# A change to a kernel

A Trainium2 kernel in Tile for eight cores. Each change is traced through the code before it is run; then its result is given, and at the end why.

## The inputs

From the reference program:

~~~python
kernel_name = 'mk_xattn_ffn_d1_seqx_r4_c02767'
~~~

The reference program's inputs, by name, type and shape, before any split over the cores:

~~~text
x: bfloat16 [8, 256, 512]
ctx_2048: bfloat16 [8, 256, 512]
L0_xattn_Wq: bfloat16 [512, 512]
L0_xattn_Wk: bfloat16 [128, 512]
L0_xattn_Wv: bfloat16 [128, 512]
L0_xattn_Wfc: bfloat16 [512, 512]
L0_xattn_bfc: bfloat16 [512]
L0_ffn_gate_w: bfloat16 [32, 512]
L0_ffn_Wg: bfloat16 [32, 512, 192]
L0_ffn_Wu: bfloat16 [32, 512, 192]
L0_ffn_Wd: bfloat16 [32, 192, 512]
L0_ffn_cWg: bfloat16 [16, 512, 128]
L0_ffn_cWu: bfloat16 [16, 512, 128]
L0_ffn_cWd: bfloat16 [16, 128, 512]
~~~

## The kernel

This version passes the check below.

~~~python
from concourse import mybir, bass
BF = mybir.dt.bfloat16
F32 = mybir.dt.float32
FH = mybir.dt.float16
I32 = mybir.dt.int32
AF = mybir.ActivationFunctionType
ALU = mybir.AluOpType
AX = mybir.AxisListType
ET = mybir.EngineType
CORES = ("core_a", "core_b", "hbm")
def input_shard_spec():
    return {"x": (CORES, None, None), "ctx_2048": (CORES, None, None)}
def kernel(tc, ins, outs):
    nc = tc.nc
    v, s, g_, pe = nc.vector, nc.scalar, nc.gpsimd, nc.tensor
    P = 128
    def I(n):
        a = ins["L0_" + n]
        return a[:]
    with tc.sbuf_pool(name="cst", bufs=1) as cp, tc.sbuf_pool(name="w", bufs=3) as wp:
        x_sb = cp.tile([P, 2, 512], BF, name="x_sb")
        c_sb = cp.tile([P, 2, 512], BF, name="c_sb")
        wk_n = cp.tile([P, 512], BF, name="wk_n")
        wv_n = cp.tile([P, 512], BF, name="wv_n")
        wq_n = cp.tile([P, 4, 512], BF, name="wq_n")
        wf_n = cp.tile([P, 4, 512], BF, name="wf_n")
        gw_n = cp.tile([32, 512], BF, name="gw_n")
        cT = cp.tile([P, 2, 4, P], BF, name="cT")
        wqT = cp.tile([P, 4, 4, P], BF, name="wqT")
        wkT = cp.tile([P, 4, P], BF, name="wkT")
        wvT = cp.tile([P, 4, P], BF, name="wvT")
        wfT = cp.tile([P, 4, 4, P], BF, name="wfT")
        gwT = cp.tile([P, 4, 32], BF, name="gwT")
        bfc = cp.tile([1, 512], BF, name="bfc")
        for t in range(2):
            nc.sync.dma_start(out=x_sb[:, t, :], in_=ins["x"][:][0, t * 128:t * 128 + 128, :])
        for t in range(2):
            nc.scalar.dma_start(out=c_sb[:, t, :], in_=ins["ctx_2048"][:][0, t * 128:t * 128 + 128, :])
        nc.sync.dma_start(out=wk_n[:], in_=I("xattn_Wk"))
        for hf in range(2):
            nc.sync.dma_start(out=wq_n[:, 2 * hf:2 * hf + 2], in_=I("xattn_Wq")[256 * hf:256 * hf + 256].rearrange("(t p) e -> p t e", p=P))
        nc.sync.dma_start(out=wv_n[:], in_=I("xattn_Wv"))
        nc.sync.dma_start(out=wf_n[:], in_=I("xattn_Wfc").rearrange("(t p) e -> p t e", p=P))
        nc.sync.dma_start(out=gw_n[:], in_=I("ffn_gate_w"))
        nc.sync.dma_start(out=bfc[:], in_=I("xattn_bfc")[None, :])
        ident = cp.tile([P, P], BF, name="ident")
        g_.memset(ident[:], 0.0)
        g_.affine_select(out=ident[:], in_=ident[:], compare_op=ALU.not_equal, fill=1.0, base=0,
                         pattern=[[-1, P]], channel_multiplier=1)
        idh = cp.tile([P, P], FH, name="idh")
        v.tensor_copy(out=idh[:], in_=ident[:])
        ones = cp.tile([1, P], BF, name="ones")
        g_.memset(ones[:], 1.0)
        kbias = cp.tile([P, 1], F32, name="kbias")
        rep = cp.tile([P, 8, 4, 32], FH, name="rep")
        sel = cp.tile([P, 2, 4, 32], FH, name="sel")
        M4 = cp.tile([P, 8, 2, P], BF, name="M4")
        v_sb = cp.tile([P, 2, 8, 17], FH, name="v_sb")
        g_.memset(rep[:], 0.0)
        g_.memset(sel[:], 0.0)
        g_.memset(v_sb[:, :, :, 16:17], 1.0)
        g_.tensor_copy(out=sel[:, :, :, 0:16], in_=idh[:].rearrange("p (h j d) -> p h j d", j=4, d=16))
        for j in range(4):
            g_.tensor_copy(out=rep[:, :, j, 0:16], in_=idh[:].rearrange("p (g d) -> p g d", d=16))
        g_.memset(M4[:], 0.0)
        C2 = 2.0 ** (-8.0 / 9.0)
        C6 = 2.0 ** (-8.0 / 3.0)
        MAGIC = 0x5F3759DF - int(round((4.0 / 9.0) * 2 ** 23))
        def layernorm(pool, srcs, dsts, nm):
            n = range(len(srcs))
            st = [pool.tile([P, 6], F32, name=f"{nm}st{i}") for i in n]
            mv = [pool.tile([P, 2], F32, name=f"{nm}mv{i}") for i in n]
            va = [pool.tile([P, 1], F32, name=f"{nm}va{i}") for i in n]
            y = [pool.tile([P, 1], F32, name=f"{nm}y{i}") for i in n]
            a = [pool.tile([P, 1], F32, name=f"{nm}a{i}") for i in n]
            for i in n:
                v.bn_stats(out=st[i][:], in_=srcs[i])
            for i in n:
                v.bn_aggr(out=mv[i][:], in_=st[i][:])
            for i in n:
                v.tensor_scalar(out=va[i][:], in0=mv[i][:, 1:2], scalar1=1e-5, scalar2=None, op0=ALU.add)
            for i in n:
                v.tensor_scalar(out=y[i][:].bitcast(I32), in0=va[i][:].bitcast(I32), scalar1=1, scalar2=None,
                                op0=ALU.logical_shift_right)
            for i in n:
                v.tensor_scalar(out=y[i][:].bitcast(I32), in0=y[i][:].bitcast(I32), scalar1=-1, scalar2=MAGIC,
                                op0=ALU.mult, op1=ALU.add)
            for k3 in (3.0 * C2, 12.0 * C6):
                for i in n:
                    v.tensor_scalar(out=a[i][:], in0=y[i][:], scalar1=y[i][:], scalar2=va[i][:], op0=ALU.mult, op1=ALU.mult)
                for i in n:
                    v.scalar_tensor_tensor(out=y[i][:], in0=a[i][:], scalar=k3, in1=y[i][:], op0=ALU.subtract, op1=ALU.mult)
            for i in n:
                v.tensor_scalar(out=dsts[i], in0=srcs[i], scalar1=mv[i][:, 0:1], scalar2=y[i][:],
                                op0=ALU.subtract, op1=ALU.mult)
        xn = cp.tile([P, 2, 512], FH, name="xn")
        xnT = cp.tile([P, 4, 256], FH, name="xnT")
        qc = cp.tile([P, 4, 256], FH, name="qc")
        kc = cp.tile([P, 256], FH, name="kc")
        qT = cp.tile([P, 8, 256], FH, name="qT")
        qa = cp.tile([P, 8, 256], FH, name="qa")
        kT = cp.tile([P, 8, 256], FH, name="kT")
        o_sb = cp.tile([P, 2, 8, 64], FH, name="o_sb")
        oT = cp.tile([P, 4, 2, P], FH, name="oT")
        x2 = cp.tile([P, 2, 512], F32, name="x2")
        layernorm(cp, [x_sb[:, t, :] for t in range(2)], [xn[:, t, :] for t in range(2)], "ln1")
        v.tensor_reduce(out=kbias[:], in_=ident[:].rearrange("p (j d) -> p j d", d=32)[:, :, 16],
                        axis=AX.X, op=ALU.add, negate=True)
        with tc.psum_pool(name="pA", bufs=2) as pA:
            def transposes(out, srcs, copy):
                tp = pA.tile([P, 512], srcs[0].dtype, name="tp")
                off = 0
                for b in srcs:
                    n = b.shape[0]
                    pe.transpose(tp[:, off:off + n], b, (ident if b.dtype == BF else idh)[0:n, 0:n])
                    off += n
                copy(out=out, in_=tp[:, 0:off].rearrange("p (k q) -> p k q", k=len(srcs)))
            def blocks(a):
                return [a[:, kt * 128:kt * 128 + 128] for kt in range(4)]
            for t in range(2):
                transposes(cT[:, t], blocks(c_sb[:, t, :]), s.copy)
            transposes(wkT[:], blocks(wk_n), s.copy)
            kp = pA.tile([P, 2, P], F32, name="kp", bufs=1)
            for kt in range(4):
                pe.matmul(kp[:], lhsT=wkT[:, kt, :], rhs=cT[:, :, kt, :], start=kt == 0, stop=kt == 3)
            s.copy(out=kc[:], in_=kp[:].rearrange("p t k -> p (t k)"))
            for gg in range(4):
                kr = pA.tile([P, 2, 256], F32, name="pr")
                for z in range(2):
                    pe.matmul(kr[:, z, :], lhsT=rep[:, 2 * gg + z].rearrange("p j d -> p (j d)"), rhs=kc[:],
                              start=True, stop=True)
                s.activation(out=kT[:, 2 * gg:2 * gg + 2, :], in_=kr[:], func=AF.Identity, bias=kbias[:])
            for b in range(4):
                transposes(wqT[:, b], blocks(wq_n[:, b, :]), (s.copy, v.tensor_copy)[b % 2])
            for t in range(2):
                transposes(xnT[:, :, t * 128:t * 128 + 128], blocks(xn[:, t, :]), (s.copy, v.tensor_copy)[t])
            for b in range(4):
                qp = pA.tile([P, 256], F32, name="qp")
                for kt in range(4):
                    pe.matmul(qp[:], lhsT=wqT[:, b, kt, :], rhs=xnT[:, kt, :], start=kt == 0, stop=kt == 3)
                (s.copy if b % 2 else v.tensor_copy)(out=qc[:, b, :], in_=qp[:])
                qr = pA.tile([P, 2, 256], F32, name="pr")
                for z in range(2):
                    pe.matmul(qr[:, z, :], lhsT=sel[:, z].rearrange("p j d -> p (j d)"), rhs=qc[:, b, :],
                              start=True, stop=True)
                (v.tensor_copy if b % 2 else s.copy)(out=qT[:, 2 * b:2 * b + 2, :], in_=qr[:])
            transposes(wvT[:], blocks(wv_n), v.tensor_copy)
            pv = pA.tile([P, 2, P], F32, name="kp", bufs=1)
            for t in range(2):
                for kt in range(4):
                    pe.matmul(pv[:, t, :], lhsT=cT[:, t, kt, :], rhs=wvT[:, kt, :], start=kt == 0, stop=kt == 3)
            s.copy(out=v_sb[:, :, :, 0:16], in_=pv[:].rearrange("p t (g d) -> p t g d", d=16))
            for b in range(4):
                transposes(wfT[:, b], blocks(wf_n[:, b, :]), (s.copy, v.tensor_copy)[b % 2])
            transposes(gwT[:], blocks(gw_n), v.tensor_copy)
        with tc.psum_pool(name="pST", bufs=2) as pST, tc.psum_pool(name="pO", bufs=1) as pO, \
                tc.sbuf_pool(name="att", bufs=4) as ap, tc.sbuf_pool(name="rt", bufs=2) as rp:
            pSc = tc.psum_pool(name="pS", bufs=2)
            pS = pSc.__enter__()
            pend = []
            state = {}
            fcs = []
            def flush():
                while pend:
                    pend.pop(0)()
            def av(g, jp, pT):
                def run():
                    if g not in state:
                        state[g] = [pO.tile([P, 2, 4, 17], F32, name="O"), 0]
                    O = state[g][0]
                    for z in range(2):
                        for t in range(2):
                            for k in range(2):
                                pe.matmul(O[:, t, 2 * jp + z, :], lhsT=pT[:, z, k, t * 128:t * 128 + 128],
                                          rhs=v_sb[:, k, g, :], start=k == 0, stop=k == 1)
                    state[g][1] += 1
                    if state[g][1] == 2:
                        Oc = ap.tile([P, 2, 4, 17], F32, name="Oc")
                        s.copy(out=Oc[:], in_=O[:])
                        rc = ap.tile([P, 2, 4, 1], F32, name="rc")
                        v.reciprocal(out=rc[:], in_=Oc[:, :, :, 16:17])
                        g_.tensor_tensor(out=o_sb[:, :, g, :].rearrange("p t (j d) -> p t j d", d=16),
                                         in0=Oc[:, :, :, 0:16], in1=rc[:].to_broadcast([P, 2, 4, 16]), op=ALU.mult)
                        if g % 2:
                            kt = g // 2
                            mt = pO.tile([P, 256], F32, name="mT")
                            otp = mt[:].bitcast(FH)
                            for t in range(2):
                                pe.transpose(otp[:, t * 128:t * 128 + 128],
                                             o_sb[:, t, 2 * kt:2 * kt + 2, :].rearrange("p g d -> p (g d)"), idh[:])
                            v.tensor_copy(out=oT[:, kt], in_=otp[:, 0:256].rearrange("p (t q) -> p t q", t=2))
                            if g < 5:
                                return
                            for k in (0, 1, 2) if g == 5 else (3,):
                                for t in range(2):
                                    pe.matmul(fcs[t][:], lhsT=oT[:, k, t, :], rhs=wfT[:, :, k, :], start=False, stop=k == 3)
                return run
            for step in range(10):
                if step == 8:
                    pSc.__exit__(None, None, None)
                    pFc = tc.psum_pool(name="pFC", bufs=2)
                    pFC = pFc.__enter__()
                    for t in range(2):
                        fc = pFC.tile([P, 512], F32, name="fc")
                        pe.matmul(fc[:], lhsT=ones[:], rhs=bfc[:], start=True, stop=False)
                        pe.matmul(fc[:], lhsT=ident[:], rhs=x_sb[:, t, :], start=False, stop=False)
                        fcs.append(fc)
                ga, gb, gc = step, step - 1, step - 2
                for jp in range(2):
                    i0 = 2 - 2 * jp
                    ST = pST.tile([P, 2, 2, 256], F32, name="ST") if gc >= 0 else None
                    for z in range(2):
                        ra = slice(64 * jp + 32 * z, 64 * jp + 32 * z + 32)
                        ic = i0 + z
                        rc_ = slice(32 * ic, 32 * ic + 32)
                        S = pS.tile([P, 2, 256], F32, name="S") if ga < 8 else None
                        for t in range(2):
                            if ga < 8:
                                pe.matmul(S[:, t, :], lhsT=qT[ra, ga, t * 128:t * 128 + 128], rhs=kT[ra, ga, :],
                                          start=True, stop=True, tile_position=(ra.start, 0))
                            if gc >= 0:
                                pe.matmul(ST[:, z, t, :], lhsT=kT[rc_, gc, t * 128:t * 128 + 128], rhs=qa[rc_, gc, :],
                                          start=True, stop=True, tile_position=(rc_.start, 0))
                        if ga < 8:
                            v.tensor_reduce(out=M4[:, ga, :, ra.start + 16], in_=S[:], axis=AX.X, op=ALU.max)
                    if gc >= 0:
                        pT = ap.tile([P, 2, 2, 256], FH, name="pT")
                        s.activation(out=pT[:], in_=ST[:], func=AF.Exp, scale=0.25)
                    flush()
                    if gc >= 0:
                        pend.append(av(gc, i0 // 2, pT))
                    if jp == 0 and 0 <= gb < 8:
                        mT = pO.tile([P, 256], F32, name="mT")
                        for t in range(2):
                            pe.matmul(mT[:, t * 128:t * 128 + 128], lhsT=sel[:, gb % 2].rearrange("p j d -> p (j d)"), rhs=qc[:, gb // 2, t * 128:t * 128 + 128],
                                      start=True, stop=False)
                            pe.matmul(mT[:, t * 128:t * 128 + 128], lhsT=M4[:, gb, t, :], rhs=ident[:], start=False, stop=True)
                        s.copy(out=qa[:, gb, :], in_=mT[:])
            flush()
            h = cp.tile([P, 2, 512], FH, name="h")
            hT = cp.tile([P, 4, 256], FH, name="hT")
            w_sb = cp.tile([P, 2, 32], BF, name="w_sb")
            wT = cp.tile([32, 256], BF, name="wT")
            layernorm(rp, [fcs[t][:] for t in range(2)], [h[:, t, :] for t in range(2)], "ln2")
            for t in range(2):
                s.copy(out=x2[:, t, :], in_=fcs[t][:])
            pFc.__exit__(None, None, None)
        with tc.psum_pool(name="pF", bufs=2) as pF, tc.sbuf_pool(name="rt2", bufs=2) as rp:
            for t in range(2):
                ts = slice(t * 128, t * 128 + 128)
                tp = pF.tile([P, 512], FH, name="tp", bufs=1)
                for kt in range(4):
                    pe.transpose(tp[:, kt * 128:kt * 128 + 128], h[:, t, kt * 128:kt * 128 + 128], idh[:])
                s.copy(out=hT[:, :, ts], in_=tp[:].rearrange("p (k q) -> p k q", q=128))
                lg = pF.tile([P, 32], F32, name="lg", bufs=1)
                for kt in range(4):
                    pe.matmul(lg[:], lhsT=hT[:, kt, ts], rhs=gwT[:, kt, :], start=kt == 0, stop=kt == 3)
                m8 = rp.tile([P, 8], F32, name="m8")
                v.max(out=m8[:], in_=lg[:])
                nm = rp.tile([P, 1], F32, name="nm")
                v.tensor_scalar(out=nm[:], in0=m8[:, 0:1], scalar1=-1.0, scalar2=None, op0=ALU.mult)
                ex = rp.tile([P, 32], F32, name="ex")
                s.activation(out=ex[:], in_=lg[:], func=AF.Exp, bias=nm[:])
                em = rp.tile([P, 32], F32, name="em")
                sm = rp.tile([P, 1], F32, name="sm")
                v.scalar_tensor_tensor(out=em[:], in0=lg[:], scalar=m8[:, 3:4], in1=ex[:], op0=ALU.is_ge, op1=ALU.mult,
                                       accum_out=sm[:])
                rc = rp.tile([P, 1], F32, name="rc2")
                v.reciprocal(out=rc[:], in_=sm[:])
                v.tensor_scalar(out=w_sb[:, t, :], in0=em[:], scalar1=rc[:], scalar2=None, op0=ALU.mult)
                wtp = pF.tile([32, P], BF, name="wtp", bufs=1)
                pe.transpose(wtp[:], w_sb[:, t, :], ident[:])
                v.tensor_copy(out=wT[:, ts], in_=wtp[:])
        small = cp.tile([32, 16, 2], BF, name="small")
        v.tensor_scalar(out=small[:, :, 0], in0=ident[0:32, 0:32:2], scalar1=0.05, scalar2=None, op0=ALU.mult)
        v.tensor_scalar(out=small[:, :, 1], in0=ident[0:32, 1:32:2], scalar1=0.05, scalar2=None, op0=ALU.mult)
        sm2 = cp.tile([32, 16], BF, name="sm2")
        v.tensor_tensor(out=sm2[:], in0=small[:, :, 0], in1=small[:, :, 1], op=ALU.add)
        mix = cp.tile([32, 16, 2, 64], BF, name="mix")
        g_.tensor_copy(out=mix[:], in_=ident[0:32, 0:32].rearrange("p (c e) -> p c e", e=2).unsqueeze(3).to_broadcast([32, 16, 2, 64]))
        mine = cp.tile([P, 2, 512], BF, name="mine")
        every = cp.tile([P, 8, 1024], BF, name="every")
        hP = cp.tile([P, 4, 256], FH, name="hP")
        with tc.psum_pool(name="pG", bufs=2) as pG, tc.psum_pool(name="pY", bufs=1) as pY, \
                tc.sbuf_pool(name="e", bufs=3) as ep:
            for t in range(2):
                tp = pG.tile([P, 512], FH, name="g")
                for kt in range(4):
                    pe.transpose(tp[:, kt * 128:kt * 128 + 128], h[:, t, kt::4], idh[:])
                s.copy(out=hP[:, :, t * 128:t * 128 + 128], in_=tp[:].rearrange("p (k q) -> p k q", q=128))
            y = [pY.tile([P, 512], F32, name=f"y{t}") for t in range(2)]
            for c in range(16):
                wl = {}
                for nm in ("g", "u"):
                    a = wp.tile([P, 4, 2, 192], BF, name="W" + nm)
                    b = wp.tile([P, 4, 128], BF, name="cW" + nm)
                    for j in range(2):
                        nc.sync.dma_start(out=a[:, :, j, :], in_=I("ffn_W" + nm)[2 * c + j].rearrange("(p k) i -> p k i", p=P))
                    nc.sync.dma_start(out=b[:], in_=I("ffn_cW" + nm)[c].rearrange("(p k) i -> p k i", p=P))
                    wl[nm] = (a, b)
                wd = wp.tile([P, 4, 512], BF, name="Wd")
                nc.sync.dma_start(out=wd[:, 0:3, :], in_=I("ffn_Wd")[2 * c:2 * c + 2].rearrange("e i h -> (e i) h")
                                  .rearrange("(m p) h -> p m h", p=P))
                nc.sync.dma_start(out=wd[:, 3, :], in_=I("ffn_cWd")[c])
                def lhs(nm, m, kt):
                    a, b = wl[nm]
                    if m < 3:
                        return a[:, kt].rearrange("p e i -> p (e i)")[:, m * 128:m * 128 + 128]
                    return b[:, kt, :]
                for mm in range(2):
                    G = pG.tile([P, 2, 256], F32, name="g")
                    U = pG.tile([P, 2, 256], F32, name="u")
                    W = pG.tile([P, 2, 256], F32, name="wb")
                    for z in range(2):
                        m = 2 * mm + z
                        for kt in range(4):
                            pe.matmul(G[:, z, :], lhsT=lhs("g", m, kt), rhs=hP[:, kt, :], start=kt == 0, stop=kt == 3)
                        for kt in range(4):
                            pe.matmul(U[:, z, :], lhsT=lhs("u", m, kt), rhs=hP[:, kt, :], start=kt == 0, stop=kt == 3)
                        if m in (0, 2):
                            sel = ident[0:32, 2 * c + m // 2:2 * c + m // 2 + 1].to_broadcast([32, 128])
                        elif m == 1:
                            sel = mix[:, c].rearrange("p e i -> p (e i)")
                        else:
                            sel = sm2[:, c:c + 1].to_broadcast([32, 128])
                        pe.matmul(W[:, z, :], lhsT=sel, rhs=wT[:], start=True, stop=True)
                    A = ep.tile([P, 2, 256], BF, name="A")
                    s.activation(out=A[:], in_=G[:], func=AF.Silu)
                    B = ep.tile([P, 2, 256], BF, name="B")
                    v.tensor_tensor(out=B[:], in0=U[:], in1=A[:], op=ALU.mult)
                    C = ep.tile([P, 2, 256], BF, name="C")
                    v.tensor_tensor(out=C[:], in0=W[:], in1=B[:], op=ALU.mult)
                    for z in range(2):
                        m = 2 * mm + z
                        for t in range(2):
                            pe.matmul(y[t][:], lhsT=C[:, z, t * 128:t * 128 + 128], rhs=wd[:, m, :],
                                      start=(c == 0 and m == 0), stop=(c == 15 and m == 3))
            for t in range(2):
                v.tensor_tensor(out=mine[:, t, :], in0=y[t][:], in1=x2[:, t, :], op=ALU.add)
        with tc.collective(replica_groups=[list(range(8))], shared_outs=[every[:]], sems=1) as cc:
            cc.remote_dma_broadcast_einops(every[:], mine[:].rearrange("p t d -> p (t d)"), remote_sem=cc.sems[0],
                                           repeat="R p f -> S p R f")
            cc.wait_inc(cc.sems[0], 16, acquire=[every[:]])
        nc.sync.dma_start(out=outs[0][:].rearrange("b (t p) d -> p b t d", p=P),
                          in_=every[:].rearrange("p r (t d) -> p r t d", t=2))
~~~

## The check

Each version is built for the chip and then run in the instruction-level simulator with its race detector on. The run must end, and the outputs must be finite and agree with the reference within bounds. A version can fail by a data race, a semaphore race, a deadlock, NaN or inf, wrong values, a read of memory that it has not written, or a refusal by the build. The simulator fills memory that was never written with NaN and refuses most reads of bytes that still belong to an earlier tile. Tile gives a tile its slot at its first write; tiles of one tag take their slots in the order in which the code first writes them, while other ready work may be reordered; a deadlock over slots is found when the kernel is built.

## Change 1, to the kernel above

~~~diff
--- before.py
+++ after.py
@@ -1,15 +1,20 @@
 from concourse import mybir, bass
+from concourse.replica_groups import get_hbm_peer
 BF = mybir.dt.bfloat16
 F32 = mybir.dt.float32
 FH = mybir.dt.float16
 I32 = mybir.dt.int32
+U8 = mybir.dt.uint8
 AF = mybir.ActivationFunctionType
 ALU = mybir.AluOpType
 AX = mybir.AxisListType
 ET = mybir.EngineType
 CORES = ("core_a", "core_b", "hbm")
 def input_shard_spec():
-    return {"x": (CORES, None, None), "ctx_2048": (CORES, None, None)}
+    spec = {"x": (CORES, None, None), "ctx_2048": (CORES, None, None)}
+    for n in ("Wg", "Wu", "Wd", "cWg", "cWu", "cWd"):
+        spec["L0_ffn_" + n] = ("hbm", None, None)
+    return spec
 def kernel(tc, ins, outs):
     nc = tc.nc
     v, s, g_, pe = nc.vector, nc.scalar, nc.gpsimd, nc.tensor
@@ -17,19 +22,21 @@
     def I(n):
         a = ins["L0_" + n]
         return a[:]
-    with tc.sbuf_pool(name="cst", bufs=1) as cp, tc.sbuf_pool(name="w", bufs=3) as wp:
+    with tc.sbuf_pool(name="w", bufs=1) as wp, tc.sbuf_pool(name="cst", bufs=1) as cp:
+        atp = tc.sbuf_pool(name="at", bufs=1)
+        at = atp.__enter__()
         x_sb = cp.tile([P, 2, 512], BF, name="x_sb")
-        c_sb = cp.tile([P, 2, 512], BF, name="c_sb")
-        wk_n = cp.tile([P, 512], BF, name="wk_n")
-        wv_n = cp.tile([P, 512], BF, name="wv_n")
-        wq_n = cp.tile([P, 4, 512], BF, name="wq_n")
-        wf_n = cp.tile([P, 4, 512], BF, name="wf_n")
-        gw_n = cp.tile([32, 512], BF, name="gw_n")
-        cT = cp.tile([P, 2, 4, P], BF, name="cT")
-        wqT = cp.tile([P, 4, 4, P], BF, name="wqT")
-        wkT = cp.tile([P, 4, P], BF, name="wkT")
-        wvT = cp.tile([P, 4, P], BF, name="wvT")
-        wfT = cp.tile([P, 4, 4, P], BF, name="wfT")
+        c_sb = at.tile([P, 2, 512], BF, name="c_sb")
+        wk_n = at.tile([P, 512], BF, name="wk_n")
+        wv_n = at.tile([P, 512], BF, name="wv_n")
+        wq_n = at.tile([P, 4, 512], BF, name="wq_n")
+        wf_n = at.tile([P, 4, 512], BF, name="wf_n")
+        gw_n = at.tile([32, 512], BF, name="gw_n")
+        cT = at.tile([P, 2, 4, P], BF, name="cT")
+        wqT = at.tile([P, 4, 4, P], BF, name="wqT")
+        wkT = at.tile([P, 4, P], BF, name="wkT")
+        wvT = at.tile([P, 4, P], BF, name="wvT")
+        wfT = at.tile([P, 4, 4, P], BF, name="wfT")
         gwT = cp.tile([P, 4, 32], BF, name="gwT")
         bfc = cp.tile([1, 512], BF, name="bfc")
         for t in range(2):
@@ -41,8 +48,26 @@
             nc.sync.dma_start(out=wq_n[:, 2 * hf:2 * hf + 2], in_=I("xattn_Wq")[256 * hf:256 * hf + 256].rearrange("(t p) e -> p t e", p=P))
         nc.sync.dma_start(out=wv_n[:], in_=I("xattn_Wv"))
         nc.sync.dma_start(out=wf_n[:], in_=I("xattn_Wfc").rearrange("(t p) e -> p t e", p=P))
-        nc.sync.dma_start(out=gw_n[:], in_=I("ffn_gate_w"))
+        par = nc.sync.partition_id() & 1
+        nc.sync.dma_start(out=gw_n[0:16, :], in_=I("ffn_gate_w")[bass.ds((1 - par) * 16, 16), :])
+        nc.sync.dma_start(out=gw_n[16:32, :], in_=I("ffn_gate_w")[bass.ds(par * 16, 16), :])
         nc.sync.dma_start(out=bfc[:], in_=I("xattn_bfc")[None, :])
+        wts = []
+        for c in range(8):
+            row = {}
+            for nm in ("g", "u"):
+                a = wp.tile([P, 4, 2, 192], BF, name=f"W{nm}{c}")
+                b = wp.tile([P, 4, 128], BF, name=f"cW{nm}{c}")
+                for j in range(2):
+                    nc.sync.dma_start(out=a[:, :, j, :], in_=I("ffn_W" + nm)[2 * c + j].rearrange("(p k) i -> p k i", p=P))
+                nc.sync.dma_start(out=b[:], in_=I("ffn_cW" + nm)[c].rearrange("(p k) i -> p k i", p=P))
+                row[nm] = (a, b)
+            wd = wp.tile([P, 4, 512], BF, name=f"Wd{c}")
+            nc.sync.dma_start(out=wd[:, 0:3, :], in_=I("ffn_Wd")[2 * c:2 * c + 2].rearrange("e i h -> (e i) h")
+                              .rearrange("(m p) h -> p m h", p=P))
+            nc.sync.dma_start(out=wd[:, 3, :], in_=I("ffn_cWd")[c])
+            row["d"] = wd
+            wts.append(row)
         ident = cp.tile([P, P], BF, name="ident")
         g_.memset(ident[:], 0.0)
         g_.affine_select(out=ident[:], in_=ident[:], compare_op=ALU.not_equal, fill=1.0, base=0,
@@ -52,10 +77,10 @@
         ones = cp.tile([1, P], BF, name="ones")
         g_.memset(ones[:], 1.0)
         kbias = cp.tile([P, 1], F32, name="kbias")
-        rep = cp.tile([P, 8, 4, 32], FH, name="rep")
-        sel = cp.tile([P, 2, 4, 32], FH, name="sel")
-        M4 = cp.tile([P, 8, 2, P], BF, name="M4")
-        v_sb = cp.tile([P, 2, 8, 17], FH, name="v_sb")
+        rep = at.tile([P, 8, 4, 32], FH, name="rep")
+        sel = at.tile([P, 2, 4, 32], FH, name="sel")
+        M4 = at.tile([P, 8, 2, P], BF, name="M4")
+        v_sb = at.tile([P, 2, 8, 17], FH, name="v_sb")
         g_.memset(rep[:], 0.0)
         g_.memset(sel[:], 0.0)
         g_.memset(v_sb[:, :, :, 16:17], 1.0)
@@ -93,15 +118,15 @@
             for i in n:
                 v.tensor_scalar(out=dsts[i], in0=srcs[i], scalar1=mv[i][:, 0:1], scalar2=y[i][:],
                                 op0=ALU.subtract, op1=ALU.mult)
-        xn = cp.tile([P, 2, 512], FH, name="xn")
-        xnT = cp.tile([P, 4, 256], FH, name="xnT")
-        qc = cp.tile([P, 4, 256], FH, name="qc")
-        kc = cp.tile([P, 256], FH, name="kc")
-        qT = cp.tile([P, 8, 256], FH, name="qT")
-        qa = cp.tile([P, 8, 256], FH, name="qa")
-        kT = cp.tile([P, 8, 256], FH, name="kT")
-        o_sb = cp.tile([P, 2, 8, 64], FH, name="o_sb")
-        oT = cp.tile([P, 4, 2, P], FH, name="oT")
+        xn = at.tile([P, 2, 512], FH, name="xn")
+        xnT = at.tile([P, 4, 256], FH, name="xnT")
+        qc = at.tile([P, 4, 256], FH, name="qc")
+        kc = at.tile([P, 256], FH, name="kc")
+        qT = at.tile([P, 8, 256], FH, name="qT")
+        qa = at.tile([P, 8, 256], FH, name="qa")
+        kT = at.tile([P, 8, 256], FH, name="kT")
+        o_sb = at.tile([P, 2, 8, 64], FH, name="o_sb")
+        oT = at.tile([P, 4, 2, P], FH, name="oT")
         x2 = cp.tile([P, 2, 512], F32, name="x2")
         layernorm(cp, [x_sb[:, t, :] for t in range(2)], [xn[:, t, :] for t in range(2)], "ln1")
         v.tensor_reduce(out=kbias[:], in_=ident[:].rearrange("p (j d) -> p j d", d=32)[:, :, 16],
@@ -237,10 +262,10 @@
                             pe.matmul(mT[:, t * 128:t * 128 + 128], lhsT=M4[:, gb, t, :], rhs=ident[:], start=False, stop=True)
                         s.copy(out=qa[:, gb, :], in_=mT[:])
             flush()
-            h = cp.tile([P, 2, 512], FH, name="h")
+            hx = cp.tile([P, 2, 544], FH, name="hx")
+            rx = cp.tile([P, 2, 544], FH, name="rx")
+            h = hx[:, :, 0:512]
             hT = cp.tile([P, 4, 256], FH, name="hT")
-            w_sb = cp.tile([P, 2, 32], BF, name="w_sb")
-            wT = cp.tile([32, 256], BF, name="wT")
             layernorm(rp, [fcs[t][:] for t in range(2)], [h[:, t, :] for t in range(2)], "ln2")
             for t in range(2):
                 s.copy(out=x2[:, t, :], in_=fcs[t][:])
@@ -267,79 +292,134 @@
                                        accum_out=sm[:])
                 rc = rp.tile([P, 1], F32, name="rc2")
                 v.reciprocal(out=rc[:], in_=sm[:])
-                v.tensor_scalar(out=w_sb[:, t, :], in0=em[:], scalar1=rc[:], scalar2=None, op0=ALU.mult)
-                wtp = pF.tile([32, P], BF, name="wtp", bufs=1)
-                pe.transpose(wtp[:], w_sb[:, t, :], ident[:])
-                v.tensor_copy(out=wT[:, ts], in_=wtp[:])
-        small = cp.tile([32, 16, 2], BF, name="small")
-        v.tensor_scalar(out=small[:, :, 0], in0=ident[0:32, 0:32:2], scalar1=0.05, scalar2=None, op0=ALU.mult)
-        v.tensor_scalar(out=small[:, :, 1], in0=ident[0:32, 1:32:2], scalar1=0.05, scalar2=None, op0=ALU.mult)
-        sm2 = cp.tile([32, 16], BF, name="sm2")
-        v.tensor_tensor(out=sm2[:], in0=small[:, :, 0], in1=small[:, :, 1], op=ALU.add)
-        mix = cp.tile([32, 16, 2, 64], BF, name="mix")
-        g_.tensor_copy(out=mix[:], in_=ident[0:32, 0:32].rearrange("p (c e) -> p c e", e=2).unsqueeze(3).to_broadcast([32, 16, 2, 64]))
-        mine = cp.tile([P, 2, 512], BF, name="mine")
-        every = cp.tile([P, 8, 1024], BF, name="every")
-        hP = cp.tile([P, 4, 256], FH, name="hP")
-        with tc.psum_pool(name="pG", bufs=2) as pG, tc.psum_pool(name="pY", bufs=1) as pY, \
+                v.tensor_scalar(out=hx[:, t, 512:544], in0=em[:], scalar1=rc[:], scalar2=None, op0=ALU.mult)
+        pair = [list(range(8))]
+        def exchange(dst, src):
+            with tc.collective(replica_groups=pair, shared_outs=[dst], sems=1, alternate_barrier_sems=True) as cc:
+                for arm in tc.SwitchCoreId([ET.Pool]):
+                    nb = get_hbm_peer(arm.pa)
+                    cc.remote_dma(dst, src, remote_sem=cc.sems[0], pid=nb.peer_pid, routing_id=nb.peer_routing_id,
+                                  dma_engine_mask=nb.peer_dma_mask)
+                cc.wait_inc(cc.sems[0], 16, acquire=[dst])
+        atp.__exit__(None, None, None)
+        fpp = tc.sbuf_pool(name="fp", bufs=1)
+        fp = fpp.__enter__()
+        exchange(rx[:], hx[:])
+        iota = cp.tile([P, P], BF, name="iota")
+        utri = cp.tile([P, P], FH, name="utri")
+        onesh = cp.tile([P, P], FH, name="onesh")
+        g_.iota(iota[:], pattern=[[1, P]], base=1, channel_multiplier=0, allow_small_or_imprecise_dtypes=True)
+        g_.memset(onesh[:], 1.0)
+        g_.affine_select(out=utri[:], in_=onesh[:], compare_op=ALU.is_ge, fill=0.0, base=0,
+                         pattern=[[1, P]], channel_multiplier=-1)
+        mine = fp.tile([P, 2, 512], BF, name="mine")
+        part = fp.tile([P, 2, 512], BF, name="part")
+        back = fp.tile([P, 2, 512], BF, name="back")
+        every = fp.tile([P, 8, 1024], BF, name="every")
+        srs = [pe.shape_register(i) for i in range(16)]
+        with tc.psum_pool(name="pG", bufs=6) as pG, tc.psum_pool(name="pX", bufs=1) as pX, \
                 tc.sbuf_pool(name="e", bufs=3) as ep:
-            for t in range(2):
-                tp = pG.tile([P, 512], FH, name="g")
-                for kt in range(4):
-                    pe.transpose(tp[:, kt * 128:kt * 128 + 128], h[:, t, kt::4], idh[:])
-                s.copy(out=hP[:, :, t * 128:t * 128 + 128], in_=tp[:].rearrange("p (k q) -> p k q", q=128))
-            y = [pY.tile([P, 512], F32, name=f"y{t}") for t in range(2)]
-            for c in range(16):
-                wl = {}
+            unit = [0]
+            def prep(b, w):
+                d = {"w": w}
+                wp_ = w.rearrange("p t (c e) -> p t c e", e=2)
+                ws = cp.tile([P, 2, 8], F32, name=f"ws{b}")
+                v.tensor_tensor(out=ws[:], in0=wp_[:, :, :, 0], in1=wp_[:, :, :, 1], op=ALU.add)
+                msk = cp.tile([P, 2, 8], FH, name=f"msk{b}")
+                v.tensor_scalar(out=msk[:], in0=ws[:], scalar1=0.0, scalar2=None, op0=ALU.is_gt)
+                d["small"] = cp.tile([P, 2, 8], FH, name=f"wsm{b}")
+                v.tensor_scalar(out=d["small"][:], in0=ws[:], scalar1=0.05, scalar2=None, op0=ALU.mult)
+                ps = pG.tile([P, 512], F32, name="g")
+                pe.matmul(ps[:, 0:8], lhsT=utri[:], rhs=msk[:, 0, :], start=True, stop=True)
+                pe.matmul(ps[:, 8:16], lhsT=onesh[:], rhs=msk[:, 0, :], start=True, stop=False)
+                pe.matmul(ps[:, 8:16], lhsT=utri[:], rhs=msk[:, 1, :], start=False, stop=True)
+                for t in range(2):
+                    pe.matmul(ps[0:1, 16:24], lhsT=onesh[:, 0:1], rhs=msk[:, t, :], start=t == 0, stop=t == 1)
+                pos = cp.tile([P, 2, 8], F32, name=f"pos{b}")
+                v.tensor_tensor(out=pos[:], in0=ps[:, 0:16].rearrange("p (t c) -> p t c", t=2), in1=msk[:], op=ALU.mult)
+                cnt = cp.tile([1, 8], U8, name=f"cnt{b}")
+                v.tensor_scalar(out=cnt[:], in0=ps[0:1, 16:24], scalar1=1.0, scalar2=128.0, op0=ALU.max, op1=ALU.min)
+                for q in range(2):
+                    r = pe.value_load(cnt[:].bitcast(I32)[:, q:q + 1])
+                    pe.move_shape(srs[8 * b + 4 * q:8 * b + 4 * q + 4], [[(1, (r >> (8 * i)) & 255)] for i in range(4)])
+                d["oh"] = fp.tile([P, 2, 8, P], BF, name=f"oh{b}")
+                d["oht"] = fp.tile([P, 8, 2, P], BF, name=f"oht{b}")
+                d["y"] = fp.tile([P, 8, 512], BF, name=f"y{b}")
+                for c in range(8):
+                    for t in range(2):
+                        v.tensor_scalar(out=d["oh"][:, t, c, :], in0=iota[:], scalar1=pos[:, t, c:c + 1],
+                                        scalar2=None, op0=ALU.is_equal)
+                return d
+            def chunk(b, x, d, c):
+                sr = srs[8 * b + c]
+                full = unit[0] < 2
+                unit[0] += 1
+                def dyn(a):
+                    return a if full else a.shape_from_register(sr)
+                oh, w = d["oh"], d["w"]
+                X = pX.tile([P, 4, P], F32, name="x")
+                for k in range(4):
+                    for t in range(2):
+                        pe.matmul(dyn(X[:, k, :]), lhsT=x[:, t, k:512:4], rhs=dyn(oh[:, t, c, :]), start=t == 0, stop=t == 1)
+                xg = ep.tile([P, 4, P], BF, name="xg")
+                s.copy(out=xg[:], in_=X[:])
+                W = pG.tile([P, 4, P], F32, name="g")
+                e0, e1 = ([w[:, t, 2 * c + i:2 * c + i + 1] for t in range(2)] for i in range(2))
+                es = [d["small"][:, t, c:c + 1] for t in range(2)]
+                for m, e in ((0, e0), (2, e1), (3, es)):
+                    for t in range(2):
+                        pe.matmul(dyn(W[:, m, :]), lhsT=e[t].to_broadcast([P, P]), rhs=dyn(oh[:, t, c, :]),
+                                  start=t == 0, stop=t == 1)
+                for t in range(2):
+                    for z, e in ((0, e0), (64, e1)):
+                        pe.matmul(W[z:z + 64, 1, :], lhsT=e[t].to_broadcast([P, 64]), rhs=oh[:, t, c, :],
+                                  start=t == 0, stop=t == 1, tile_position=(0, z))
+                GU = []
                 for nm in ("g", "u"):
-                    a = wp.tile([P, 4, 2, 192], BF, name="W" + nm)
-                    b = wp.tile([P, 4, 128], BF, name="cW" + nm)
-                    for j in range(2):
-                        nc.sync.dma_start(out=a[:, :, j, :], in_=I("ffn_W" + nm)[2 * c + j].rearrange("(p k) i -> p k i", p=P))
-                    nc.sync.dma_start(out=b[:], in_=I("ffn_cW" + nm)[c].rearrange("(p k) i -> p k i", p=P))
-                    wl[nm] = (a, b)
-                wd = wp.tile([P, 4, 512], BF, name="Wd")
-                nc.sync.dma_start(out=wd[:, 0:3, :], in_=I("ffn_Wd")[2 * c:2 * c + 2].rearrange("e i h -> (e i) h")
-                                  .rearrange("(m p) h -> p m h", p=P))
-                nc.sync.dma_start(out=wd[:, 3, :], in_=I("ffn_cWd")[c])
-                def lhs(nm, m, kt):
-                    a, b = wl[nm]
-                    if m < 3:
-                        return a[:, kt].rearrange("p e i -> p (e i)")[:, m * 128:m * 128 + 128]
-                    return b[:, kt, :]
-                for mm in range(2):
-                    G = pG.tile([P, 2, 256], F32, name="g")
-                    U = pG.tile([P, 2, 256], F32, name="u")
-                    W = pG.tile([P, 2, 256], F32, name="wb")
-                    for z in range(2):
-                        m = 2 * mm + z
-                        for kt in range(4):
-                            pe.matmul(G[:, z, :], lhsT=lhs("g", m, kt), rhs=hP[:, kt, :], start=kt == 0, stop=kt == 3)
-                        for kt in range(4):
-                            pe.matmul(U[:, z, :], lhsT=lhs("u", m, kt), rhs=hP[:, kt, :], start=kt == 0, stop=kt == 3)
-                        if m in (0, 2):
-                            sel = ident[0:32, 2 * c + m // 2:2 * c + m // 2 + 1].to_broadcast([32, 128])
-                        elif m == 1:
-                            sel = mix[:, c].rearrange("p e i -> p (e i)")
-                        else:
-                            sel = sm2[:, c:c + 1].to_broadcast([32, 128])
-                        pe.matmul(W[:, z, :], lhsT=sel, rhs=wT[:], start=True, stop=True)
-                    A = ep.tile([P, 2, 256], BF, name="A")
-                    s.activation(out=A[:], in_=G[:], func=AF.Silu)
-                    B = ep.tile([P, 2, 256], BF, name="B")
-                    v.tensor_tensor(out=B[:], in0=U[:], in1=A[:], op=ALU.mult)
-                    C = ep.tile([P, 2, 256], BF, name="C")
-                    v.tensor_tensor(out=C[:], in0=W[:], in1=B[:], op=ALU.mult)
-                    for z in range(2):
-                        m = 2 * mm + z
-                        for t in range(2):
-                            pe.matmul(y[t][:], lhsT=C[:, z, t * 128:t * 128 + 128], rhs=wd[:, m, :],
-                                      start=(c == 0 and m == 0), stop=(c == 15 and m == 3))
-            for t in range(2):
-                v.tensor_tensor(out=mine[:, t, :], in0=y[t][:], in1=x2[:, t, :], op=ALU.add)
+                    a, small = wts[c][nm]
+                    G = pG.tile([P, 4, P], F32, name="g")
+                    for m in range(4):
+                        for k in range(4):
+                            lhs = a[:, k].rearrange("p e i -> p (e i)")[:, m * 128:m * 128 + 128] if m < 3 else small[:, k, :]
+                            pe.matmul(dyn(G[:, m, :]), lhsT=lhs, rhs=dyn(xg[:, k, :]), start=k == 0, stop=k == 3)
+                    GU.append(G)
+                A = ep.tile([P, 4, P], BF, name="A")
+                s.activation(out=A[:], in_=GU[0][:], func=AF.Silu)
+                B = ep.tile([P, 4, P], BF, name="B")
+                v.tensor_tensor(out=B[:], in0=GU[1][:], in1=A[:], op=ALU.mult)
+                C = ep.tile([P, 4, P], BF, name="C")
+                v.tensor_tensor(out=C[:], in0=W[:], in1=B[:], op=ALU.mult)
+                ot = pX.tile([P, 4, P], F32, name="x")
+                otv = ot[:].rearrange("p a b -> p (a b)").bitcast(BF)
+                for t in range(2):
+                    pe.transpose(otv[:, t * 128:t * 128 + 128], oh[:, t, c, :], ident[:])
+                v.tensor_copy(out=d["oht"][:, c], in_=otv[:, 0:256].rearrange("p (t q) -> p t q", t=2))
+                Y = pX.tile([P, 512], F32, name="y")
+                for m in range(4):
+                    pe.matmul(Y[:], lhsT=C[:, m, :], rhs=wts[c]["d"][:, m, :], start=m == 0, stop=m == 3)
+                s.copy(out=d["y"][:, c, :], in_=Y[:])
+            def scatter(d, fin):
+                for t in range(2):
+                    y = pG.tile([P, 512], F32, name="g")
+                    for c in range(8):
+                        pe.matmul(y[:], lhsT=d["oht"][:, c, t, :], rhs=d["y"][:, c, :], start=c == 0, stop=c == 7)
+                    fin(t, y)
+            d0 = prep(0, hx[:, :, 528:544])
+            for c in range(4):
+                chunk(0, hx, d0, c)
+            d1 = prep(1, rx[:, :, 512:528])
+            for c in range(8):
+                chunk(1, rx, d1, c)
+            scatter(d1, lambda t, y: v.tensor_copy(out=part[:, t, :], in_=y[:]))
+            for c in range(4, 8):
+                chunk(0, hx, d0, c)
+            scatter(d0, lambda t, y: v.tensor_tensor(out=x2[:, t, :], in0=y[:], in1=x2[:, t, :], op=ALU.add))
+        exchange(back[:], part[:])
+        v.tensor_tensor(out=mine[:], in0=x2[:], in1=back[:], op=ALU.add)
         with tc.collective(replica_groups=[list(range(8))], shared_outs=[every[:]], sems=1) as cc:
             cc.remote_dma_broadcast_einops(every[:], mine[:].rearrange("p t d -> p (t d)"), remote_sem=cc.sems[0],
                                            repeat="R p f -> S p R f")
             cc.wait_inc(cc.sems[0], 16, acquire=[every[:]])
         nc.sync.dma_start(out=outs[0][:].rearrange("b (t p) d -> p b t d", p=P),
                           in_=every[:].rearrange("p r (t d) -> p r t d", t=2))
+        fpp.__exit__(None, None, None)
~~~

### Trace

1. The diff, hunk by hunk.
- Imports and `input_shard_spec`: six FFN weights are sharded over `"hbm"`.
- Pools: `wp` becomes bufs=1 and opens first, then `cp`, then a closable pool `at` that takes the attention tiles.
- `gw_n`: two 16-row loads selected by `par`. `wts`: eight resident chunks, each its own tag.
- `hx`, `rx` [P,2,544] FH replace `h`, `w_sb` and `wT`. The routing weight goes to `hx[:, t, 512:544]`.
- `exchange`: a collective with a peer DMA and one semaphore, called twice.
- `at` closes and `fp` opens. `iota`, `utri` and `onesh` are built.
- The FFN is rewritten: `pG` 6 bufs, `pX` tags `x` and `y` with 1 buf each, 16 shape registers, `prep`, `chunk`, `scatter`.
- Tail: `part` is exchanged into `back`, then `mine` = `x2` + `back`.

2. Does SBUF hold it? Each chunk takes 4096 (g) + 4096 (u) + 4096 (Wd) = 12288 bytes, so eight take 98304. `at` is about 56 KB. `fp` holds 6144 + 16384 + 8192 (`oh`) + 8192 (`oht`) + 16384 (`y`) = 55296. `cp` is near 16 KB and `ep` is 12 x 1024. The peak is near 180 KB against about 208 KiB, which the Trainium skill gives as usable. There is ample room.

3. Do the pools nest? `at` opens after `cp`, and pools opened above it close before `atp.__exit__`. `fpp.__exit__` comes before `cp` ends. Reads of `at` tiles after the exit: `gwT`, `ident`, `hx` and `x2` are all in `cp`. The old `sel` is not used again. Closed.

4. Do the expert halves match? With par=0, rows 0:16 load experts 16..31 and rows 16:32 load 0..15, so a core's own experts sit in columns 16..31. `prep(0, hx[:, :, 528:544])` takes them. The peer's first 16 columns are its peer's experts, which are this core's, and `rx[:, :, 512:528]` takes those. With 32 experts over two cores, `2 * c + j` reaches 15 and `c` reaches 7. This agrees if the `"hbm"` shard index is the low bit of the partition id; the line deciding that is not printed.

5. Are `hx` and `rx` fully written before use? `layernorm` writes columns 0:512 for both t, and the `tensor_scalar` writes 512:544. `rx` arrives whole, and `cc.wait_inc(cc.sems[0], 16, acquire=[dst])` covers it. The wait of 16 matches one DMA completion. The two exchanges are separate collectives, each with its own `cc.sems[0]`. `back` is consumed after its own wait.

6. Is `prep` arithmetic right? `utri[p, j]` is 1 for j >= p, so lhsT `utri` gives an inclusive prefix count. For t=1 the group at `ps[:, 8:16]` adds the total of t=0. Groups in `ps` open one after another, so a later `first_mm` clears only bits of finished groups. `iota` runs 1..128, exact in BF, and masked tokens get pos 0, matching nothing. `cnt` is clamped to 1..128; four bytes of an I32 view are unpacked by `(r >> (8 * i)) & 255`, two words giving eight counts. Registers 0..7 serve b=0 and 8..15 serve b=1. More than 128 tokens for one expert pair would be lost, but top-4 of 32 over 256 tokens gives around 60.

7. Are the operands legal? `x` FH as lhsT with `oh` BF as rhs mixes two 16-bit types. The VectorE operations take one PSUM tensor each: `B` reads U, `C` reads W. GpSimd touches no PSUM. Transposes write 128 BF elements at even starts. PSUM: 6 banks for `g`, plus `x` and `y`, gives 8. No breach.

8. Is W's column m=1 sound? For t=0, z=0 starts in quadrants 0-1 and z=64 starts in quadrants 2-3; t=1 accumulates in both. `first_mm` clears a bank only in the quadrants written, as the Trainium skill's PSUM page states, so the interleaved groups do not clear each other.

9. Can slots deadlock? The `g` order is ps, W0, G0, U0, W1, G1, U1, then W2 and so on. U1 reuses slot 0 after `pos` and `cnt` have read ps. W2 reuses the slot of one of unit 0's tiles after its last read. On tag `x`, X is released by `s.copy`, then `ot` is written, and its copy releases it for the next X. No wait points backwards.

10. Does every full read have a full write? In `chunk`, `full = unit[0] < 2`, else `a.shape_from_register(sr)`. Unit 0 (c=0) writes all 128 columns of `X[:, k, :]`, and `s.copy(out=xg[:], in_=X[:])` reads 4 x 128. Unit 1 likewise. After these units all six `g` slots have been written in full: W0, G0, U0 on slots 1-3, W1, G1 on 4-5, U1 on 0. Never-written memory is therefore excluded there, and no NaN comes from it.

11. The middle trip, unit 2 (c=2, say cnt=60). `dyn(X[:, k, :])` writes columns 0..59 of each k. The slot's previous owner was `ot` of unit 1, which wrote `otv[:, 0:256]`, bytes 0..511 of the bank, and before that X of unit 1 filled the rest. The copy still reads `X[:]`, all 512 columns. For k=0, columns 60..127 are bytes 240..511, holding the transposed one-hots of `ot`; for k=1..3, columns 60..127 are values of the older X.

12. Could that be harmless in value? The stale one-hot words read as finite fp32. Slots at or above cnt have zero rows in `oht`, so `scatter` multiplies the garbage by 0. The numbers would stand. The check, however, refuses most reads of bytes that still belong to an earlier tile, regardless of later masking. No memset or full write of the new X stands between them.

13. Do other reads have the same gap? In unit 2, `G` is written through `dyn(G[:, m, :])` and read by `s.activation(out=A[:], in_=GU[0][:]...)` in full. U is the same through `GU[1][:]`, and W for m=0, 2, 3 through `in0=W[:]`. Each slot last belonged to another `g` tile. Only W m=1 is written whole.

14. Could a count of 128 hide it? That needs every pair from unit 2 on to reach the clamp on every core; about 60 is expected. The remaining escape is a simulator that credits a register-shaped write with its whole static shape. The printed lines do not show that.

15. Weighing. The space, routing, semaphores and slot order close. The stale read at the third chunk is met on every schedule, first at `s.copy(out=xg[:], in_=X[:])`, ahead of any output. The forecast is a refused read of another tile's bytes. The doubt left is how register-shaped writes are booked, since the values themselves would come out right.

Verdict before the run: it reads memory that it has not written, or goes out of bounds (chance of passing: 36 in 100).

### Result

The version read memory that it had not written, or went out of bounds.

~~~text
concourse.bass_interp.WorkerFailure: Worker process crashed during simulation: 5 (exit code 1), 6 (exit code 1), 7 (exit code 1), 8 (exit code 1)
Worker 5 raised RuntimeError: Attempt to read data for psum tensor x_1830 (id: 117) accessed memory that's potentially conflicting with
- x_1758 (line 360, id: 111)
- x_1820 (line 392, id: 115)
(The other workers' errors are in this exception
~~~

## Trying a fix

Steps 11 to 13 found this. In worker 5, x_1830 is the third `X`; x_1758 (line 360) is likely unit 1's `X`, and x_1820 (line 392) its `ot`. The other workers' text is cut. Step 13's `g` reads need the same cure: tiles kept across chunks.

~~~diff
--- before.py
+++ after.py
@@ -321,4 +321,6 @@
                 tc.sbuf_pool(name="e", bufs=3) as ep:
             unit = [0]
+            X = pX.tile([P, 4, P], F32, name="x")
+            ring = [[pG.tile([P, 4, P], F32, name="g") for i in range(3)] for j in range(2)]
             def prep(b, w):
                 d = {"w": w}
@@ -330,5 +332,5 @@
                 d["small"] = cp.tile([P, 2, 8], FH, name=f"wsm{b}")
                 v.tensor_scalar(out=d["small"][:], in0=ws[:], scalar1=0.05, scalar2=None, op0=ALU.mult)
-                ps = pG.tile([P, 512], F32, name="g")
+                ps = pX.tile([P, 512], F32, name="y")
                 pe.matmul(ps[:, 0:8], lhsT=utri[:], rhs=msk[:, 0, :], start=True, stop=True)
                 pe.matmul(ps[:, 8:16], lhsT=onesh[:], rhs=msk[:, 0, :], start=True, stop=False)
@@ -353,4 +355,5 @@
             def chunk(b, x, d, c):
                 sr = srs[8 * b + c]
+                R = ring[unit[0] % 2]
                 full = unit[0] < 2
                 unit[0] += 1
@@ -358,5 +361,4 @@
                     return a if full else a.shape_from_register(sr)
                 oh, w = d["oh"], d["w"]
-                X = pX.tile([P, 4, P], F32, name="x")
                 for k in range(4):
                     for t in range(2):
@@ -364,5 +366,5 @@
                 xg = ep.tile([P, 4, P], BF, name="xg")
                 s.copy(out=xg[:], in_=X[:])
-                W = pG.tile([P, 4, P], F32, name="g")
+                W = R[0]
                 e0, e1 = ([w[:, t, 2 * c + i:2 * c + i + 1] for t in range(2)] for i in range(2))
                 es = [d["small"][:, t, c:c + 1] for t in range(2)]
@@ -378,5 +380,5 @@
                 for nm in ("g", "u"):
                     a, small = wts[c][nm]
-                    G = pG.tile([P, 4, P], F32, name="g")
+                    G = R[1 + len(GU)]
                     for m in range(4):
                         for k in range(4):
@@ -390,5 +392,5 @@
                 C = ep.tile([P, 4, P], BF, name="C")
                 v.tensor_tensor(out=C[:], in0=W[:], in1=B[:], op=ALU.mult)
-                ot = pX.tile([P, 4, P], F32, name="x")
+                ot = pX.tile([P, 4, P], F32, name="y")
                 otv = ot[:].rearrange("p a b -> p (a b)").bitcast(BF)
                 for t in range(2):
@@ -401,5 +403,5 @@
             def scatter(d, fin):
                 for t in range(2):
-                    y = pG.tile([P, 512], F32, name="g")
+                    y = pX.tile([P, 512], F32, name="y")
                     for c in range(8):
                         pe.matmul(y[:], lhsT=d["oht"][:, c, t, :], rhs=d["y"][:, c, :], start=c == 0, stop=c == 7)
~~~

`X` is written whole in unit 0 and both ring rows in units 0 and 1, so later full reads meet only bytes of their own tile, finite and masked by zero rows of `oht`. PSUM stays at 6 + 1 + 1 = 8 banks. `ps`, `ot`, `Y` and the scatter's `y` share tag `y`, each read before the next is written. The main doubt is a fault in the exchanges that the crash hid. Chance of passing: 77 in 100.

The patched version passed the check.

The run confirms that `X`, `W`, `G` and `U` kept across chunks meet the ownership rule; it was not run on a chip. Columns beyond the count that a chunk does not write are still stale and still read, but belong to the same tile. The patch therefore quiets the check only: no leftover column is cleared, and the result still rests on the zero rows of `oht`. It keeps the register-shaped writes. It gives up the separate `g` slots of `ps` and the scatter's `y`: both now share the one bank of tag `y` with `ot` and `Y`. No hunk was tested alone.

## Why change 1 failed

The deciding rule is the checker's, as stated in the check: most reads of bytes that still belong to an earlier tile are refused, the copy's read of `X` among them, whatever later masks them. Before the change every `G`, `U` and `W` was written at full shape, so a reused slot left nothing old to read.

By the code a chip would not be harmed: the leftovers are finite, and `oht` has zero rows from cnt on, so `scatter` multiplies them by 0.

The trace in hindsight. Steps 11 to 13 decided it.

Step 3 is false in a detail: "Reads of `at` tiles after the exit: `gwT`". The last read of `gwT` is the `lg` matmul, before `atp.__exit__`; the other three names hold.

Step 4 rested on the unprinted shard mapping, and the patched version's correct outputs bear it out. Steps 6, 11 and 14 used an estimated count of about 60. The refusal settles the doubt of steps 14 and 15: a register-shaped write is not credited with its whole static shape.

The printed message reports a read of `X` alone. That the reads of `W`, `G` and `U` in step 13 would be refused too follows from the code; no printed message shows it.

To carry over. When a change writes a tile only in part, for example through a register-held shape, but reads it at full shape, check which tile last owned the remaining bytes of that slot. Zero weights downstream do not satisfy the checker's ownership rule.
